# A change to a kernel

A Trainium2 kernel in raw Bass. Each change is traced through the code before it is run; then its result is given, and at the end why.

## The inputs

From the reference program:

~~~python
kernel_name = 'mk_adaln_ffn_d2_seqx_r8_1b1389'
~~~

The reference program's inputs, by name, type and shape:

~~~text
x: float32 [64, 32, 512]
itok_B_8_3872: int32 [64]
itok_B_3_7: int32 [64]
L0_cond_log_dt: float32 [32]
L0_cond_C: float32 [32, 64, 2]
L0_cond_log_A_real: float32 [32, 64]
L0_cond_A_imag: float32 [32, 64]
L0_cond_D: float32 [32]
L0_ffn_W_gate: float32 [1376, 512]
L0_ffn_W_up: float32 [1376, 512]
L0_ffn_W_down: float32 [512, 1376]
L1_cond_weight: float32 [8, 512, 512]
L1_ffn_route_w: float32 [8, 512]
L1_ffn_A: float32 [8, 16, 512]
L1_ffn_Bw: float32 [8, 512, 16]
~~~

## The kernel

This version passes the check below. Parts that the changes do not touch are left out, as marked.

~~~python
from contextlib import ExitStack
import concourse.bass as bass
from concourse import mybir
ALU = mybir.AluOpType
ACT = mybir.ActivationFunctionType
F32 = mybir.dt.float32
F32R = mybir.dt.float32r
I32 = mybir.dt.int32
AX_X = mybir.AxisListType.X
P = 128
B, H, L = 64, 32, 512
N_STATE = 64
D_FF = 1376
E, R = 8, 16
C = L // P
F = -(-D_FF // P)
ER = E * R
Z = E + ER
NA = 16
NB = L // NA
TOK = B * H
TILE = 512
NT = TOK // TILE
ND = NT // 2
BT = TILE // H
BD = 2 * BT
G = TILE // P
HALF = TILE // 2
GB = P // H
# ... lines 30 to 42 left out
W_A11, W_A12, W_A22, W_S1, W_S2, W_S3, W_S4 = range(7)
Y_B11, Y_B21, Y_B22, Y_T1, Y_T2, Y_T3, Y_T4 = range(7)
# ... lines 45 to 50 stand in the diff
        at = [16512]
        def sb(name, shape, dt, off=None):
            size = 4
            for n in shape[1:]:
                size *= n
            if off is None:
                off, at[0] = at[0], at[0] + -(-size // 32) * 32
            return nc.alloc_sbuf_tensor_at(name, shape, dt, offset=off)
# ... lines 59 to 61 left out
        def sem(name):
            return ctx.enter_context(nc.semaphore(name))
        def ps(name):
            return ctx.enter_context(nc.psum_tensor(name, [P, 512], F32))
        MBYTES = GB * C * Z * 4
        AWBYTES = C * Z * 4
        r_y, r_uy, r_h = region(57344), region(H * 1024 + 512), region(14 * 2048)
        r_whi, r_wlo = region(14336), region(14336)
        r_st, r_sum = region(8192), region(8192)
        r_t, r_x = region(7 * 2048), region(8192)
        r_mb, r_wht = region(MBYTES), region(5120)
# ... lines 73 to 75 left out
        h_a = sb("h_a", [P, 8, TILE], F32, r_uy)
        h_b = sb("h_b", [P, 14, TILE], F32, r_h)
# ... lines 78 to 87 left out
        hs_hi = [sb("hs_hi0", [P, TILE], F32R, r_whi + 7168), sb("hs_hi1", [P, TILE], F32R, r_whi + 11264)]
        hs_lo = [sb("hs_lo0", [P, TILE], F32R, r_whi + 9216), sb("hs_lo1", [P, TILE], F32R, r_wlo + 11264)]
        r_ds = region(4096)
        ds = [sb("ds0", [P, 2, L], F32R, r_ds), sb("ds1", [P, 2, L], F32R, r_wlo + 7168),
# ... lines 92 to 97 stand in the diff
        mb1 = sb("mb1", [P, GB, C, Z], F32, r_t)
        mb2 = sb("mb2", [P, GB, C, Z], F32, r_uy + 24576)
        mby = [sb(f"mby{i}", [P, GB, C, Z], F32, r_y + i * MBYTES) for i in range(6)]
        wht_hi = sb("wht_hi", [P, TILE], F32R, r_wht)
        wht_lo = sb("wht_lo", [P, TILE], F32R, r_wht + 2048)
# ... lines 103 to 139 left out
        bk = [ps(f"bk{i}") for i in range(8)]
        sum_ps, rest_ps, odd_ps = [bk[0], bk[1]], bk[2], [bk[3], bk[4]]
        s_ps, z_ps = bk[6], bk[7]
        conv_ps = [bk[0], bk[1], bk[3], bk[4]]
# ... lines 144 to 153 stand in the diff
        we_part = [sem(f"we_part{i}") for i in range(C)]
        we_half = [sem(f"we_half{i}") for i in range(2)]
        we_in = [sem(f"we_in{e}") for e in range(E)]
        ut_in = sem("ut_in")
        toep_in = [sem(f"toep_in{i}") for i in range(4)]
        stage_in = [sem(f"stage_in{i}") for i in range(2)]
        wd_in = [sem(f"wd_in{i}") for i in range(2)]
        x1_in = [sem(f"x1_in{i}") for i in range(2)]
# ... lines 162 to 170 left out
        k_done, k_ready, mask_done, ids_done = sem("k_done"), sem("k_ready"), sem("mask_done"), sem("ids_done")
# ... lines 172 to 174 left out
        sums_done, whi_done, wlo_done = sem("sums_done"), sem("whi_done"), sem("wlo_done")
        p1_done, p2_done, p3_done, p4_done = sem("p1_done"), sem("p2_done"), sem("p3_done"), sem("p4_done")
        p5_done, p6_done, p7_done = sem("p5_done"), sem("p6_done"), sem("p7_done")
        p1_copied, base_copied, both_copied = sem("p1_copied"), sem("base_copied"), sem("both_copied")
        gate_e_done, gate_o_done, up_o_done = sem("gate_e_done"), sem("gate_o_done"), sem("up_o_done")
        silu_e_done, silu_o_done = sem("silu_e_done"), sem("silu_o_done")
# ... lines 181 to 186 stand in the diff
        o_done, out_ready, route = sem("o_done"), sem("out_ready"), sem("route")
        end_x1, end_zs, end_wh, end_wht_ps = sem("end_x1"), sem("end_zs"), sem("end_wh"), sem("end_wht_ps")
        end_wht, end_whtlo, end_o, end_out = sem("end_wht"), sem("end_whtlo"), sem("end_o"), sem("end_out")
        def over(i, n):
            return small[:, i, :].unsqueeze(2).to_broadcast([P, H, n])
        def index(k, n):
            return con[:, k:k + n].unsqueeze(1).to_broadcast([P, H, n])
# ... lines 194 to 199 left out
        def y_raw(d, block, heads):
            odd, low = {Y_B11: (0, 0), Y_B21: (0, 1), Y_B22: (1, 1), None: (1, 0)}[block]
# ... lines 202 to 215 left out
        def part_count(d, f, part):
            return PARTS * (d * F + f) + part
        def left_step(eng, m):
            t, f = divmod(m, F)
            if f == F - 1:
                eng.wait_ge(chunk_done, C * (t + 1))
            else:
                eng.wait_ge(step_done, t * (F - 1) + f + 1)
        def free_step(eng, m):
            t, f = divmod(m, F)
            if t % 2 == 0 and f < 2:
# ... lines 227 to 242 stand in the diff
            if t == 1:
# ... lines 244 to 250 left out
        block = ctx.enter_context(nc.Block())
        @block.sync
        def _(sp):
# ... lines 254 to 294 left out
            def load_toep(pair):
                if pair >= 4:
                    sp.wait_ge(conv_done, pair - 3)
                sp.dma_start(toep[:, pair % 4, :, :],
                             bass.AP(k_dram, pair * 2 * KROW + 1, [[1, P], [KROW, 2], [1, L]])).then_inc(toep_in[pair % 4], 16)
# ... lines 300 to 305 stand in the diff
                sp.dma_start(ds_dram[f], wd_pair[:, :, :].rearrange("p i d -> p (i d)").bitcast(F32)).then_inc(ds_out, 16)
            def load_ds(m):
                d, j = divmod(m, 2 * F)
                if j == 0 and d:
                    left_step(sp, 2 * F - 1)
                if j == 1:
                    sp.wait_ge(p3_done, d * F + F - 1)
                if j in (2, 3):
                    sp.wait_ge(wlo_done, part_count(d, F - 1, PART_D))
                if j >= 4:
                    left_step(sp, m - 4)
                if m < F:
# ... lines 318 to 323 stand in the diff
                for c in range(C):
                    sp.wait_ge(out_ready, t * C + c + 1)
                    sp.dma_start(out[t * C + c], x1[t % 2][:, c, :]).then_inc(out_done, 16)
# ... lines 327 to 341 left out
            for f in range(F):
                if f == F - 1:
                    load_ds(0)
# ... lines 345 to 350 stand in the diff
                    load_w(0, f + 4)
            load_ds(1)
# ... lines 353 to 362 left out
            for f in range(4, F):
                load_w(1, f)
# ... lines 365 to 379 stand in the diff
                a, k = divmod(i, 2)
                sp.wait_ge(end_out, i + 1)
                sp.dma_start(out[last + 2 * k:last + 2 * k + 2, :, a * HALF:(a + 1) * HALF].rearrange("c p d -> p c d"),
# ... lines 383 to 404 left out
        def dve_route(dve, t, p):
            dve.wait_ge(z_done, t * G + 2 * p + 2)
            dve_pick(dve, t * 2 + p, z_ps)
            if t or p:
                dve.wait_ge(wht_ps, t * 2 + p)
            dve_weigh(dve, z_ps).then_inc(wh_done, 1)
        def dve_wht(dve, t):
            dve.wait_ge(wht_done, t + 1)
            if t:
                dve.wait_ge(o_done, t * C)
            dve.tensor_tensor(wht_lo[:, :], s_ps[:, :], wht_hi[:, :].bitcast(F32), ALU.subtract).then_inc(whtlo_done, 1)
        def dve_out(dve, t, c):
            dve.wait_ge(o_done, t * C + c + 1)
            dve.tensor_tensor(x1[t % 2][:, c, :], [z_ps, s_ps][c % 2][:, :], x1[t % 2][:, c, :], ALU.add).then_inc(out_ready, 1)
        def dve_x1(dve, t, c):
            dve.wait_ge(chunk_done, t * C + c + 1)
# ... lines 421 to 432 stand in the diff
            if step == "route":
                dve.wait_ge(end_zs, a + 1)
                dve_pick(dve, t * 2 + a, end_z[a])
# ... lines 436 to 442 left out
            if step == "out":
                dve.wait_ge(end_o, 2 * a + k + 1)
                rows, sums_ = (v.rearrange("p (c h b) -> p c h b", c=2, h=H) for v in
# ... lines 446 to 501 left out
        def dve_gate_up(dve, d):
            for f in range(F + 1):
                n, b = d * F + f, 2 * d * F
                ahead = f < F - 1 and (d or f)
                if f >= 2:
                    dve_odd_h(dve, n - 2, f - 2)
                if f >= 1:
                    dve_odd_up(dve, n - 1, f - 1)
                if f == F:
                    dve_even_gate(dve, n - 1, f - 1)
                if ahead:
# ... lines 513 to 519 stand in the diff
                    dve_out(dve, 0, 2 * f + 1)
                if d and f in (3, 6):
                    dve_route(dve, 1, (f - 3) // 3)
                if d and f == 7:
                    dve_wht(dve, 1)
                if d and f in (8, 9):
                    dve_out(dve, 1, 2 * (f - 8))
                    dve_out(dve, 1, 2 * (f - 8) + 1)
                if ahead:
                    dve_split_w(dve, d, f + 1, PART_C)
                    dve_split_w(dve, d, f + 1, PART_B)
                if f >= 1:
                    dve_odd_gate(dve, n - 1, f - 1)
                if d == 0 and f == 2:
                    dve.wait_ge(b2hi_done, 1)
                    dve.tensor_tensor(b2_lo[:, :], b2_raw[:, :], b2_hi[:, :].bitcast(F32), ALU.subtract).then_inc(b2lo_done, 1)
                if ahead:
# ... lines 537 to 543 stand in the diff
            dve_odd_h(dve, d * F + F - 1, F - 1)
        def dve_y1(dve, i):
# ... lines 546 to 552 left out
        def dve_down(dve, t):
            for f in range(2 if t % 2 == 0 else 0, F):
                if t % 2 and f == 1:
                    dve_x1(dve, t - 1, 0)
                    dve_x1(dve, t - 1, 1)
                dve_split_step(dve, t * F + f)
                if t % 2 and f in (1, 2):
                    dve_x1(dve, t - 1, f + 1)
                if t == 0:
                    for i in range(2 * (f - 2), 2 * (f - 1)):
                        dve_y1(dve, i)
# ... lines 564 to 578 stand in the diff
                dve_x1(dve, 1, 1)
                dve_split_w(dve, 1, 0, PART_C)
                dve_x1(dve, 1, 2)
                dve_x1(dve, 1, 3)
                dve_split_w(dve, 1, 0, PART_B)
                dve_split_w(dve, 1, 0, PART_D)
        def dve_s4d(dve):
            count = {s4d: 0, s4d_em: 0}
            def step(chain, ins):
# ... lines 588 to 718 left out
        def _(dve):
# ... lines 720 to 738 left out
            for pair in range(PAIRS):
                q, s = divmod(pair, 4)
                dve.wait_ge(conv_done, pair + 1)
                for k in range(2):
                    last = dve.tensor_tensor(uy[:, :, 2 * pair + k, :, :].rearrange("p d c b -> p d (c b)"),
# ... lines 744 to 755 left out
            for block, splits in ((Y_T1, 1), (Y_T2, 1), (Y_T3, 2), (Y_T4, 3)):
                dve_t(dve, 0, 3, block)
# ... lines 758 to 768 stand in the diff
            act.wait_ge(wht_ps, 2 * t + 2)
            if t:
                act.wait_ge(o_done, t * C)
            act.activation(wht_hi[:, :], s_ps[:, :], ACT.Copy).then_inc(wht_done, 1)
# ... lines 773 to 789 left out
        def act_split_y(act, d, q, i):
            heads, block = y_heads(d, q), Y_ORDER[i]
# ... lines 792 to 798 left out
        def act_split_wd(act, f):
# ... lines 800 to 802 left out
            act.activation(wd_pair[:, 0, :], wd_raw[:, f % 2, :], ACT.Copy).then_inc(wdhi_done, 1)
        def act_split_step(act, m):
            t, f = divmod(m, F)
            s = m % 2
# ... lines 807 to 812 stand in the diff
                ahead = f < F - 1 and (d or f)
                if f >= 1:
                    act.wait_ge(p7_done, n)
                    if n > 1:
                        act.wait_ge(up_o_done, n - 1)
# ... lines 818 to 825 stand in the diff
                        act.wait_ge(gate_e_done, n)
                    act.activation(p1_sb[:, :], sum_ps[f % 2][:, :], ACT.Copy).then_inc(p1_copied, 1)
# ... lines 828 to 835 left out
                if f < F:
# ... lines 837 to 839 left out
                    act.activation(base_sb[f % 2][:, :], sum_ps[f % 2][:, :], ACT.Copy).then_inc(base_copied, 1)
                if ahead:
                    act_split_w(act, d, f + 1, PART_B)
                    act_split_w(act, d, f + 1, PART_D)
                if d == 0 and f == 2:
                    act.wait_ge(b2_in, 16)
# ... lines 846 to 856 stand in the diff
                if t == 0:
                    for i in range((f - 2) * 10 // 9, (f - 1) * 10 // 9):
# ... lines 859 to 866 stand in the diff
        def copy_aw(act, e):
# ... lines 868 to 870 left out
            for k in range(2):
                last = act.activation(aw_sb[:, e % 4, 2 * k:2 * k + 2, :].rearrange("p c z -> p (c z)"),
# ... lines 873 to 875 left out
        def _(act):
# ... lines 877 to 898 left out
            act.activation(k_sb[:, H // 2:H, :].rearrange("a h b -> a (h b)"), k_ps[1][0:NA, :], ACT.Copy).then_inc(k_copied, 1)
            for e in range(5, E):
                copy_aw(act, e)
            for f in range(2):
                for part in (PART_A, PART_C, PART_B, PART_D):
                    act_split_w(act, 0, f, part)
# ... lines 905 to 914 stand in the diff
                act.wait_ge(o_done, (NT - 1) * C)
                act.activation(wht_hi[:, tok], [s_ps, z_ps][a][:, 0:HALF], ACT.Copy).then_inc(end_wht, 1)
        @block.gpsimd
        def _(pool):
# ... lines 919 to 926 left out
            def blocks_of_w(d, f):
                n, s = d * F + f, f % 2
                a11, a12, a21, a22 = (stage[:, s, g, 2 * P * k:2 * P * (k + 1)] for g in range(2) for k in range(2))
                pool.wait_ge(stage_in[s], stage_count(d, f))
                if n >= 2:
                    was = (d, f - 2) if f >= 2 else (0, F - 1 - f)
                    pool.wait_ge(wlo_done, part_count(*was, PART_D))
                pool.tensor_tensor(sums[:, s, 0, :], a21, a22, ALU.add).then_inc(s_step, 1)
                pool.wait_ge(s_step, 2 * n + 1)
                pool.tensor_tensor(sums[:, s, 1, :], sums[:, s, 0, :], a11, ALU.subtract).then_inc(s_step, 1)
# ... lines 937 to 942 stand in the diff
                    b = t * BT + g * GB + j
                    e = pool.value_load(id_row[0:1, b:b + 1], min_val=0, max_val=E - 1)
                    pool.dma_start(slot[:, j, :, :], aw_dram[:, bass.ds(e * (C * Z), C * Z)].rearrange("p (c z) -> p c z", c=C)).then_inc(arrived, 16)
# ... lines 946 to 955 left out
                blocks_of_y(q)
# ... lines 957 to 968 stand in the diff
            gather(0, 2)
            pool.wait_ge(z_done, 2)
            gather(0, 3)
            for f in range(F):
# ... lines 973 to 976 left out
                if f in (3, 4):
                    pool.wait_ge(z_done, G + f - 2)
                    gather(1, f - 1)
            pool.wait_ge(z_done, 2 * G)
# ... lines 981 to 1000 stand in the diff
                b = first + i * GB
                last = pe.transpose(rows.rearrange("p (h b) -> p b h", h=H)[:, b:b + GB, :], wh[:, i, :], ident)
            return last
        def pe_expand(pe, c, out_ps, tok, start):
            d = slice(c * P, (c + 1) * P)
            pe.matmul(out_ps, b2_hi[:, d], wht_hi[:, tok], start=start, stop=False, skip_group_check=True)
            pe.matmul(out_ps, b2_hi[:, d], wht_lo[:, tok], start=False, stop=False, skip_group_check=True)
# ... lines 1008 to 1014 stand in the diff
                    pe.wait_ge(aw_copied, E)
            if g == 2:
                pe.wait_ge(wh_done, t * 2 + 1)
            pe_z(pe, t, g, z_ps, range(C)).then_inc(z_done, 1)
        def pe_wht(pe, t, p):
            pe.wait_ge(wh_done, t * 2 + p + 1)
            if p == 0 and t:
                pe.wait_ge(out_ready, t * C)
            pe_turn(pe, s_ps[:, :], 2 * p * GB).then_inc(wht_ps, 1)
        def pe_out(pe, t, c):
            if c == 0:
                pe.wait_ge(b2lo_done, 1)
                pe.wait_ge(whtlo_done, t + 1)
            if c >= 2:
                pe.wait_ge(out_ready, t * C + c - 1)
            pe_expand(pe, c, [z_ps, s_ps][c % 2][:, :], slice(0, TILE), True).then_inc(o_done, 1)
# ... lines 1031 to 1043 stand in the diff
            if step == "wht":
                pe.wait_ge(end_wh, a + 1)
                pe.wait_ge(out_ready, t * C)
                pe_turn(pe, [s_ps, z_ps][a][:, 0:HALF], 0).then_inc(end_wht_ps, 1)
            if step == "out":
                if k == 0:
                    pe.wait_ge(end_whtlo, a + 1)
                for i in range(2):
                    last = pe_expand(pe, 2 * k + i, end_bank(a, k)[:, i * HALF:(i + 1) * HALF], tok, i == 0)
                last.then_inc(end_o, 1)
# ... lines 1054 to 1143 left out
        def pe_down_bank(pe, t, i):
# ... lines 1145 to 1154 left out
            else:
                if i == 0:
                    pe.wait_ge(h_e_done, n)
                if i == 1:
                    pe.wait_ge(gate_o_done, n)
                if i >= 2:
                    pe.wait_ge(x1_done, (t - 1) * C + i - 1)
        def pe_down(pe, t):
# ... lines 1163 to 1181 stand in the diff
                        pe_down_bank(pe, t, c)
                    last = pe_down_chunk(pe, m, c, banks[c][:, :], slice(0, TILE), f == 0, f == F - 1)
                    if f == F - 1:
# ... lines 1185 to 1190 stand in the diff
            def aw(e):
                if e >= 2:
                    pe.wait_ge(we_in[e], 16)
                    pe.wait_ge(aw_copied, e - 1)
                for ic in range(C):
# ... lines 1196 to 1199 left out
                    for oc in range(C):
                        last = pe.matmul(aw_ps[e % 2][ic // 2][:, (ic % 2) * Z:(ic % 2 + 1) * Z],
# ... lines 1202 to 1220 left out
            def conv(pair, s):
                pe.wait_ge(toep_in[s], (pair - s) * 4 + 16)
                pe.wait_ge(y_done, pair - 3 + Y_FREE)
                for k in range(2):
                    cols = conv_ps[s][:, k * C * B:(k + 1) * C * B].rearrange("p (d x) -> p d x", d=ND)
                    for i in range(C):
                        last = pe.matmul(cols[:, :, i * BD:C * BD], toep[:, s, k, i * P:(i + 1) * P],
                                         uy[:, :, bass.ds(pair * 2 + k, 1), 0:C - i, :].rearrange("p d o c b -> p d (o c b)"),
                                         start=(k == 0 and i == 0), stop=(i == C - 1), skip_group_check=True)
                last.then_inc(conv_done, 1)
            with pe.Fori(0, PAIRS // 4) as i:
# ... lines 1232 to 1241 stand in the diff
    import numpy as np
    import concourse.bacc as bacc
# ... lines 1244 to 1285 left out
~~~

## The check

Each version is built for the chip and then run in the instruction-level simulator with its race detector on. The run must end, and the outputs must be finite and agree with the reference within bounds. A version can fail by a data race, a semaphore race, a deadlock, NaN or inf, wrong values, a read of memory that it has not written, or a refusal by the build. The simulator fills memory that was never written with NaN and refuses most reads of bytes that still belong to an earlier tile. The race detector takes semaphore waits and drains, with what follows from them, as order. Queue order serves between TensorE's matmuls and transposes, except in the row-tile case below; on another engine it does not order a compute instruction's write after an earlier compute instruction's read, whatever the distance. It also counts as data races, when nothing orders them, two engines on one PSUM bank and 32-partition quadrant, reads included; two matmuls from different row tiles of one tiling mode into one bank and quadrant; and two Pool instructions in which different Q7 cores both read or both write the same 16 partitions, the cores being counted from each operand's start partition. A wait on an engine's compute instruction covers its earlier compute instructions. Most reads of SBUF or PSUM bytes last written under another tensor's name are refused, padding included.

## Change 1, to the kernel above

~~~diff
--- before.py
+++ after.py
@@ -45,6 +45,18 @@
 Y_ORDER = (Y_B11, Y_T1, Y_T2, Y_B21, Y_T3, Y_T4, Y_B22)
 PART_A, PART_C, PART_B, PART_D = 1, 2, 3, 4
 PARTS = 4
+DOWN = ([("sum", "B11", "A11", g) for g in range(3)] + [("rest", "B21", "A12", g) for g in range(2)]
+        + [("sum", "T2", "S2", g) for g in range(3)] + [("rest", "B21", "A12", 2)] + [("sum", "T3", "S3", g) for g in range(3)]
+        + [("rest", "L11", "A11", None), ("sum", "L11", "A21", None)] + [("sum", "T4", "A22", g) for g in range(3)]
+        + [("odd", "T1", "S1", g) for g in range(3)] + [("odd", "L12", "A21", None), ("odd", "L12", "S3", None)]
+        + [("odd", "B22", "S4", g) for g in range(3)])
+DOWN_PAIRS = {0: (1, 2), 1: (0, 3), 2: (4,), None: (5,)}
+DOWN_H = list(dict.fromkeys((h, g) for _, h, _, g in DOWN))
+DOWN_T = [("T1", 0), ("T3", 0), ("T1", 1), ("T3", 1), ("T1", 2), ("T3", 2), ("T2", 0), ("T2", 1), ("T2", 2),
+          ("T4", 0), ("T4", 1), ("T4", 2)]
+DOWN_X = [(2, 0, 0), (7, 1, 0), (11, 1, 2), (12, 0, 0), (16, 0, 2), (20, 1, 2)]
+DOWN_UNIT = [sum(len(DOWN_PAIRS[g]) for _, _, _, g in DOWN[:i]) for i in range(len(DOWN) + 1)]
+SLOTS = 8
 def build(nc, params, consts, d_skip, lens, ids, ut, xt, wgu, wd, we, ra, b2, out):
     ctx = ExitStack()
     with ctx:
@@ -92,6 +104,13 @@
               sb("ds2", [P, 2, L], F32R, r_st), sb("ds3", [P, 2, L], F32R, r_st + 4096)]
         wd_raw = sb("wd_raw", [P, 2, L], F32, r_x)
         wd_pair = sb("wd_pair", [P, 2, L], F32R, r_x + 4096)
+        ws_raw = sb("ws_raw", [P, 4, 2, 2 * P], F32, r_mb)
+        ws = sb("ws", [P, 4, 2, 2 * P], F32R, r_mb)
+        dh_hi = [sb(f"dh_hi{i}", [P, 2, TILE], F32R, o) for i, o in enumerate((r_sum, r_whi + 7168, r_whi))]
+        dh_lo = [sb(f"dh_lo{i}", [P, 2, TILE], F32R, o) for i, o in enumerate((r_sum + 4096, r_wlo + 7168, r_wlo))]
+        t2 = [sb("t2_0", [P, 2, TILE], F32, r_t + 8704), sb("t2_1", [P, 2, TILE], F32, r_y + 53248)]
+        dw = [sb(f"dw{i}", [P, 2, 2 * P], F32R, o) for i, o in enumerate((r_ds, r_ds + 2048, r_st, r_st + 2048, r_st + 4096, r_st + 6144,
+                                                                        r_whi + 11264, r_wlo + 11264))]
         x1 = [sb("x1_0", [P, C, TILE], F32, r_x), sb("x1_1", [P, C, TILE], F32, r_uy + 16384)]
         out_half = sb("out_half", [P, 4, 2, HALF], F32, r_uy + 57344)
         mb0 = sb("mb0", [P, GB, C, Z], F32, r_mb)
@@ -144,10 +163,12 @@
         aw_ps = [[bk[2], bk[5]], [bk[6], bk[7]]]
         k_ps = conv_ps[0:2]
         down_even, down_odd = [bk[5], bk[1], bk[4], bk[2]], [bk[0], bk[3], bk[5], bk[1]]
+        down_ps = {"sum": (bk[5], bk[1]), "rest": (bk[4], bk[2]), "odd": (bk[0], bk[3])}
         end_z = [bk[2], bk[4]]
         k_dram = nc.dram_tensor("k_dram", [H, KROW], F32)
         aw_dram = nc.dram_tensor("aw_dram", [P, E * C * Z], F32)
         ds_dram = nc.dram_tensor("ds_dram", [F, P, 2 * L], F32)
+        ws_dram = nc.dram_tensor("ws_dram", [6, P, 4 * L], F32)
         par_in, con_in, ra_in, b2_in = sem("par_in"), sem("con_in"), sem("ra_in"), sem("b2_in")
         zeros_done = sem("zeros_done")
         rows_in, k_copied = sem("rows_in"), sem("k_copied")
@@ -181,6 +202,10 @@
         h_e_done, h_o_done = sem("h_e_done"), sem("h_o_done")
         hshi_done, hslo_done, wdhi_done, wdlo_done = sem("hshi_done"), sem("hslo_done"), sem("wdhi_done"), sem("wdlo_done")
         step_done, chunk_done = sem("step_done"), sem("chunk_done")
+        ws_step, ws_sums, ws_hi, ws_lo, ws_out = sem("ws_step"), sem("ws_sums"), sem("ws_hi"), sem("ws_lo"), sem("ws_out")
+        dw_in = [sem(f"dw_in{i}") for i in range(SLOTS)]
+        dt_done, dhhi_done, dhlo_done, down_done, down_added = (sem("dt_done"), sem("dhhi_done"), sem("dhlo_done"), sem("down_done"),
+                                                                sem("down_added"))
         x1_done = sem("x1_done")
         z_done, wh_done, wht_ps, wht_done = sem("z_done"), sem("wh_done"), sem("wht_ps"), sem("wht_done")
         whtlo_done, b2hi_done, b2lo_done = sem("whtlo_done"), sem("b2hi_done"), sem("b2lo_done")
@@ -227,16 +252,37 @@
                 eng.wait_ge(p3_done, (t // 2) * F + F - 1)
             else:
                 left_step(eng, m - 2)
+        def down_h(block, g):
+            if block == "T2":
+                return t2[g % 2][:, 0:len(DOWN_PAIRS[g]), :]
+            if g is None:
+                i = 12 + ("L11", "L12").index(block)
+                return h_b[:, i:i + 1, :]
+            i = {"B11": 0, "T1": 0, "B12": 1, "T3": 1, "B21": 2, "T4": 2, "B22": 3}[block]
+            if g == 2:
+                return h_b[:, 8 + i:9 + i, :]
+            return [h_a, h_b][g][:, 0:8, :].rearrange("p (n k) t -> p n k t", k=4)[:, :, i, :]
+        def h_made(eng, odd, second, g):
+            f = F - 1 if g is None else 2 * max(DOWN_PAIRS[g]) + second
+            eng.wait_ge(h_o_done if odd else h_e_done, F + f + 1)
+        def t_count(block, g):
+            return DOWN_T.index((block, g)) + 1
+        def lo_count(block, g):
+            return DOWN_H.index((block, g)) + 1
+        def left_h(eng, j):
+            last = max(i for i, (_, h, _, g) in enumerate(DOWN) if (h, g) == DOWN_H[j])
+            eng.wait_ge(down_done, 2 * last + 2)
         def ds_at(m):
             d, j = divmod(m, 2 * F)
             return j % 4, 16 * (d * (6 if j % 4 < 2 else 5) + j // 4 + 1)
-        END_X1 = [(0, slice(0, BT)), (1, slice(0, BT)), (2, slice(0, BT)), (3, slice(0, BT // 2)), (3, slice(BT // 2, BT))]
+        END_X1 = [(0, slice(0, BT)), (1, slice(0, BT // 2)), (1, slice(BT // 2, BT))]
+        END_CHUNKS = (2, 3, 0, 1)
         END_DVE = [("route", 0, 0), ("route", 1, 0), ("wht", 0, 0), ("wht", 1, 0),
                    ("out", 0, 0), ("out", 0, 1), ("out", 1, 0), ("out", 1, 1)]
-        END_PE = [("z", 0, 0), ("z", 1, 0), ("wht", 0, 0), ("warm", 0, 0), ("wht", 1, 0),
+        END_PE = [("z", 0, 0), ("z", 1, 0), ("z", 0, 1), ("z", 1, 1), ("wht", 0, 0), ("warm", 0, 0), ("wht", 1, 0),
                   ("out", 0, 0), ("out", 0, 1), ("out", 1, 0), ("out", 1, 1)]
         def end_bank(a, k):
-            return down_odd[2 * a + k]
+            return down_ps[("sum", "odd")[a]][k]
         def group_mb(t, g):
             if t == 0:
                 return [mb0, mb1][g % 2], [mb0_in, mb1_in][g % 2], 64 * (g // 2 + 1)
@@ -300,6 +346,7 @@
             def load_wd(f):
                 if f >= 2:
                     sp.wait_ge(wdlo_done, f - 1)
+                    sp.wait_ge(ws_sums, f // 2)
                 sp.dma_start(wd_raw[:, f % 2, :], wd[f]).then_inc(wd_in[f % 2], 16)
             def store_wd(f):
                 sp.wait_ge(wdlo_done, f + 1)
@@ -318,6 +365,31 @@
                     sp.wait_ge(ds_out, 16 * (m + 1))
                 slot, _ = ds_at(m)
                 sp.dma_start(ds[slot][:, :, :].rearrange("p i d -> p (i d)").bitcast(F32), ds_dram[m % F]).then_inc(ds_in[slot], 16)
+            def store_ws(p):
+                sp.wait_ge(ws_lo, p + 1)
+                sums_ = slice(0, 4) if p < 5 else slice(2, 3)
+                sp.dma_start(ws_dram[p].rearrange("p (s k) -> p s k", s=4)[:, sums_, :],
+                             ws[:, sums_, :, :].rearrange("p s i d -> p s (i d)").bitcast(F32)).then_inc(ws_out, 16)
+            def load_dw(step):
+                _, _, block, g = DOWN[step]
+                for i, p in enumerate(DOWN_PAIRS[g]):
+                    u = DOWN_UNIT[step] + i
+                    if u >= SLOTS:
+                        was = max(n for n in range(len(DOWN)) if DOWN_UNIT[n] <= u - SLOTS)
+                        sp.wait_ge(down_done, 2 * was + 2)
+                    elif u < 2:
+                        left_step(sp, 2 * F - 1)
+                    elif u < 6:
+                        sp.wait_ge(wlo_done, part_count(1, F - 1 if u < 4 else F - 2, PART_D))
+                    else:
+                        sp.wait_ge(p3_done, 2 * F - 1)
+                    if block[0] == "A":
+                        half = slice(2 * P * (block[1] == "2"), 2 * P * (block[1] == "2") + 2 * P)
+                        weights = ds_dram[2 * p + (block[2] == "2")].rearrange("p (i d) -> p i d", i=2)[:, :, half]
+                    else:
+                        n = int(block[1]) - 1
+                        weights = ws_dram[p].rearrange("p (s i d) -> p s i d", s=4, i=2)[:, n, :, :]
+                    sp.dma_start(dw[u % SLOTS][:, :, :].bitcast(F32), weights).then_inc(dw_in[u % SLOTS], 16)
             def load_x(t):
                 sp.dma_start(x1[t % 2][:, :, :], xt[t * C:(t + 1) * C].rearrange("c p d -> p c d")).then_inc(x1_in[t % 2], 16)
             def store(t):
@@ -345,6 +417,8 @@
                     load_ds(2)
                     load_ds(3)
                 store_wd(f)
+                if f % 2 or f == F - 1:
+                    store_ws(f // 2)
                 if f + 2 < F:
                     load_wd(f + 2)
                 if f + 4 < F:
@@ -365,15 +439,14 @@
                 if f == 6:
                     sp.wait_ge(out_done, 16 * C)
                     load_x(2)
-            load_ds(2 * F)
-            load_ds(2 * F + 2)
-            load_ds(2 * F + 3)
-            load_ds(2 * F + 1)
+            sp.wait_ge(ws_out, 16 * 6)
+            for step in range(5):
+                load_dw(step)
             store(1)
             sp.wait_ge(out_done, 16 * 2 * C)
             load_x(3)
-            for m in range(2 * F + 4, NT * F):
-                load_ds(m)
+            for step in range(5, len(DOWN)):
+                load_dw(step)
             store(2)
             last = NT * C - C
             for i in range(4):
@@ -421,12 +494,97 @@
             dve.wait_ge(x1_in[t % 2], 16 * (t // 2 + 1))
             x = x1[t % 2][:, c, :]
             dve.tensor_tensor(x, [down_even, down_odd][t % 2][c][:, :], x, ALU.add).then_inc(x1_done, 1)
-        def dve_end_x1(dve):
-            for c, seq in END_X1:
-                dve.wait_ge(chunk_done, (NT - 1) * C + c + 1)
-                dve.wait_ge(x1_in[1], 16 * 2)
-                x, down = (v.rearrange("p (h b) -> p h b", b=BT)[:, :, seq] for v in (x1[1][:, c, :], down_odd[c][:, :]))
-                dve.tensor_tensor(x, down, x, ALU.add).then_inc(end_x1, 1)
+        def dve_end_x1(dve, c, seq):
+            dve.wait_ge(down_done, 2 * len(DOWN) - 3 * (1 - c))
+            dve.wait_ge(down_added, 4)
+            x, down = (v.rearrange("p (h b) -> p h b", b=BT)[:, :, seq] for v in (x1[1][:, c, :], down_ps["odd"][c][:, :]))
+            dve.tensor_tensor(x, down, x, ALU.add).then_inc(end_x1, 1)
+        def dve_down_x1(dve, n):
+            step, t, first_ = DOWN_X[n]
+            if n == 3:
+                dve.wait_ge(down_added, 2)
+            if n == 5:
+                dve.wait_ge(down_added, 6)
+            for c in range(2):
+                dve.wait_ge(down_done, 2 * step + c + 1)
+                dve.wait_ge(x1_in[t], 16 * 2)
+                x = x1[t][:, first_ + c, :]
+                dve.tensor_tensor(x, down_ps[DOWN[step][0]][c][:, :], x, ALU.add).then_inc(down_added, 1)
+        def dve_down_t(dve, block, g):
+            if block == "T1":
+                dve.wait_ge(dhlo_done, lo_count("B11", g))
+                h_made(dve, 1, 0, g)
+                left, right = "B12", "B11"
+            if block == "T3":
+                dve.wait_ge(dt_done, t_count("T1", g))
+                h_made(dve, 1, 1, g)
+                left, right = "B22", "B12"
+            if block == "T2":
+                dve.wait_ge(dt_done, t_count("T1", g))
+                h_made(dve, 1, 1, g)
+                if g == 0:
+                    dve.wait_ge(h_o_done, 2 * F)
+                if g == 1:
+                    dve.wait_ge(p3_done, 2 * F)
+                if g == 2:
+                    dve.wait_ge(dhlo_done, lo_count("T2", 0))
+                    dve.wait_ge(dt_done, t_count("T4", 0))
+                left, right = "B22", "T1"
+            if block == "T4":
+                dve.wait_ge(dt_done, t_count("T2", g))
+                dve.wait_ge(dhlo_done, lo_count("B21", g))
+                left, right = "B21", "T2"
+            dve.tensor_tensor(down_h(block, g), down_h(left, g), down_h(right, g), ALU.subtract).then_inc(dt_done, 1)
+        def dve_down_lo(dve, j):
+            block, g = DOWN_H[j]
+            n = len(DOWN_PAIRS[g])
+            dve.wait_ge(dhhi_done, j + 1)
+            dve.tensor_tensor(dh_lo[j % 3][:, 0:n, :], down_h(block, g), dh_hi[j % 3][:, 0:n, :].bitcast(F32), ALU.subtract).then_inc(dhlo_done, 1)
+        def dve_split_ws(dve, p):
+            sums_ = slice(0, 4) if p < 5 else slice(2, 3)
+            dve.wait_ge(ws_hi, p + 1)
+            dve.tensor_tensor(ws[:, sums_, 1, :], ws_raw[:, sums_, 1, :], ws[:, sums_, 0, :].bitcast(F32), ALU.subtract).then_inc(ws_lo, 1)
+        def dve_down_pairs(dve):
+            dve_down_lo(dve, 2)
+            dve_down_t(dve, "T1", 2)
+            dve_down_t(dve, "T3", 2)
+            dve_down_lo(dve, 3)
+            dve_down_t(dve, "T2", 0)
+            dve_down_t(dve, "T2", 1)
+            dve_down_lo(dve, 4)
+            dve_down_lo(dve, 5)
+            dve_down_x1(dve, 0)
+            dve_down_t(dve, "T4", 0)
+            dve_down_lo(dve, 6)
+            dve_down_t(dve, "T2", 2)
+            dve_down_lo(dve, 7)
+            dve_down_t(dve, "T4", 1)
+            dve_down_lo(dve, 8)
+            dve_down_t(dve, "T4", 2)
+            dve_down_lo(dve, 9)
+            dve_down_x1(dve, 1)
+            for j in (10, 11, 12):
+                dve_down_lo(dve, j)
+            dve_down_x1(dve, 2)
+            dve_down_lo(dve, 13)
+            dve_down_lo(dve, 14)
+            dve_down_x1(dve, 3)
+            for j in (15, 16, 17):
+                dve_down_lo(dve, j)
+            dve_down_x1(dve, 4)
+            for j in (18, 19, 20):
+                dve_down_lo(dve, j)
+            dve_route(dve, 2, 0)
+            dve_down_x1(dve, 5)
+            dve_down_lo(dve, 21)
+            dve_route(dve, 2, 1)
+            dve_down_lo(dve, 22)
+            dve_end_x1(dve, *END_X1[0])
+            dve_wht(dve, 2)
+            for c in range(C):
+                dve_out(dve, 2, c)
+            for c, seq in END_X1[1:]:
+                dve_end_x1(dve, c, seq)
         def dve_end(dve, step, a, k):
             t = NT - 1
             tok, ds, seq = slice(a * HALF, (a + 1) * HALF), slice(2 * k, 2 * k + 2), slice(a * BT // 2, (a + 1) * BT // 2)
@@ -513,7 +671,11 @@
                     dve_split_w(dve, d, f + 1, PART_A)
                 if f >= 1:
                     dve_even_h(dve, n - 1, f - 1)
-                if f == F:
+                if f == F and d:
+                    dve_down_lo(dve, 1)
+                    dve_down_t(dve, "T1", 1)
+                    dve_down_t(dve, "T3", 1)
+                elif f == F:
                     dve_split_step(dve, b + 1)
                 if d and f in (0, 1):
                     dve_out(dve, 0, 2 * f)
@@ -537,7 +699,13 @@
                     dve_split_w(dve, d, f + 1, PART_D)
                 if d == 0 and f < F:
                     dve_split_wd(dve, f)
-                if f == F - 1:
+                    if f % 2 or f == F - 1:
+                        dve_split_ws(dve, f // 2)
+                if f == F - 1 and d:
+                    dve_down_lo(dve, 0)
+                    dve_down_t(dve, "T1", 0)
+                    dve_down_t(dve, "T3", 0)
+                elif f == F - 1:
                     dve_split_step(dve, b)
                 if f < F - 1:
                     dve_even_gate(dve, n, f)
@@ -564,15 +732,12 @@
                 if t == 1 and f in (0, 2, 3):
                     for i in ((18,), None, (19,), (20, 21))[f]:
                         dve_y1(dve, i)
-                if t % 2 and f == 4:
-                    dve_route(dve, t - 1, 0)
-                if t == 1 and f == 8 or t == 3 and f == 6:
-                    dve_route(dve, t - 1, 1)
-                if t == 1 and f == 10 or t == 3 and f == 8:
-                    dve_wht(dve, t - 1)
-                if t == 3 and f in (9, 10):
-                    dve_out(dve, 2, 2 * (f - 9))
-                    dve_out(dve, 2, 2 * (f - 9) + 1)
+                if t and f == 4:
+                    dve_route(dve, 0, 0)
+                if t and f == 8:
+                    dve_route(dve, 0, 1)
+                if t and f == 10:
+                    dve_wht(dve, 0)
             if t == 1:
                 dve_split_w(dve, 1, 0, PART_A)
                 dve_x1(dve, 1, 0)
@@ -758,11 +923,11 @@
                 for i in range(ready, ready + splits):
                     dve_split_y(dve, 0, 3, i)
                 ready += splits
-            for d in range(ND):
-                dve_gate_up(dve, d)
-                dve_down(dve, 2 * d)
-                dve_down(dve, 2 * d + 1)
-            dve_end_x1(dve)
+            dve_gate_up(dve, 0)
+            dve_down(dve, 0)
+            dve_down(dve, 1)
+            dve_gate_up(dve, 1)
+            dve_down_pairs(dve)
             for step, a, k in END_DVE:
                 dve_end(dve, step, a, k)
         def act_wht(act, t):
@@ -807,6 +972,30 @@
             free_step(act, m)
             act.wait_ge(h_o_done if t % 2 else h_e_done, (t // 2) * F + f + 1)
             act.activation(hs_hi[s][:, :], h_at(f, t % 2), ACT.Copy).then_inc(hshi_done, 1)
+        def act_split_ws(act, p):
+            sums_ = slice(0, 4) if p < 5 else slice(2, 3)
+            act.wait_ge(ws_sums, p + 1)
+            if p:
+                act.wait_ge(ws_out, 16 * p)
+            act.activation(ws[:, sums_, 0, :], ws_raw[:, sums_, 1, :], ACT.Copy).then_inc(ws_hi, 1)
+        def act_down_hi(act, j):
+            block, g = DOWN_H[j]
+            if j >= 3:
+                left_h(act, j - 3)
+            elif j:
+                act.wait_ge(p3_done, 2 * F - 2 + j)
+            else:
+                act.wait_ge(wlo_done, part_count(1, F - 1, PART_D))
+            if block[0] == "T":
+                act.wait_ge(dt_done, t_count(block, g))
+            else:
+                h_made(act, block in ("L12", "B22"), block in ("B21", "B22"), g)
+            n = len(DOWN_PAIRS[g])
+            act.activation(dh_hi[j % 3][:, 0:n, :], down_h(block, g), ACT.Copy).then_inc(dhhi_done, 1)
+        def act_down_pairs(act):
+            for j in range(2, len(DOWN_H)):
+                act_down_hi(act, j)
+            act_wht(act, 2)
         def act_gate_up(act, d):
             for f in range(F + 1):
                 n = d * F + f
@@ -818,8 +1007,10 @@
                     act.activation(both_sb[:, :], sum_ps[(f - 1) % 2][:, :], ACT.Copy).then_inc(both_copied, 1)
                     act.wait_ge(gate_e_done, n)
                     act.activation(gate_e[:, :], gate_e[:, :], ACT.Silu).then_inc(silu_e_done, 1)
-                if f == F:
-                    act_split_step(act, 2 * d * F + 1)
+                if f == F and d:
+                    act_down_hi(act, 1)
+                elif f == F:
+                    act_split_step(act, 1)
                 if f < F:
                     act.wait_ge(p1_done, n + 1)
                     if n:
@@ -846,11 +1037,15 @@
                     act.activation(b2_hi[:, :], b2_raw[:, :], ACT.Copy).then_inc(b2hi_done, 1)
                 if d == 0 and f < F:
                     act_split_wd(act, f)
+                    if f % 2 or f == F - 1:
+                        act_split_ws(act, f // 2)
                 if f >= 1:
                     act.wait_ge(gate_o_done, n)
                     act.activation(gate_o[:, :], gate_o[:, :], ACT.Silu).then_inc(silu_o_done, 1)
-                if f == F - 1:
-                    act_split_step(act, 2 * d * F)
+                if f == F - 1 and d:
+                    act_down_hi(act, 0)
+                elif f == F - 1:
+                    act_split_step(act, 0)
         def act_down(act, t):
             for f in range(2 if t % 2 == 0 else 0, F):
                 act_split_step(act, t * F + f)
@@ -859,8 +1054,8 @@
                         act_split_y(act, 1, i // 7, i % 7)
                 if t == 1 and f < 4:
                     act_split_y(act, 1, 1, f + 3)
-                if t == 1 and f == 10 or t == 3 and f == 8:
-                    act_wht(act, t - 1)
+                if t == 1 and f == 10:
+                    act_wht(act, 0)
             if t == 1:
                 for part in (PART_A, PART_C, PART_B, PART_D):
                     act_split_w(act, 1, 0, part)
@@ -905,10 +1100,11 @@
             for q in range(4):
                 for i in range(len(Y_ORDER) if q < 3 else 4):
                     act_split_y(act, 0, q, i)
-            for d in range(ND):
-                act_gate_up(act, d)
-                act_down(act, 2 * d)
-                act_down(act, 2 * d + 1)
+            act_gate_up(act, 0)
+            act_down(act, 0)
+            act_down(act, 1)
+            act_gate_up(act, 1)
+            act_down_pairs(act)
             for a in range(2):
                 tok = slice(a * HALF, (a + 1) * HALF)
                 act.wait_ge(end_wht_ps, a + 1)
@@ -937,6 +1133,22 @@
                 pool.tensor_tensor(sums[:, s, 2, :], a11, a21, ALU.subtract)
                 pool.wait_ge(s_step, 2 * n + 2)
                 pool.tensor_tensor(sums[:, s, 3, :], a12, sums[:, s, 1, :], ALU.subtract).then_inc(sums_done, 1)
+            def sums_of_wd(p):
+                a11, a21, a12, a22 = (wd_raw[:, i, 2 * P * k:2 * P * (k + 1)] for i in range(2) for k in range(2))
+                s1, s2, s3, s4 = (ws_raw[:, i, 1, :] for i in range(4))
+                for f in (2 * p, 2 * p + 1)[:F - 2 * p]:
+                    pool.wait_ge(wd_in[f % 2], 16 * (f // 2 + 1))
+                if p:
+                    pool.wait_ge(ws_out, 16 * p)
+                if p == 5:
+                    pool.tensor_tensor(s3, a11, a21, ALU.subtract).then_inc(ws_sums, 1)
+                    return
+                pool.tensor_tensor(s1, a21, a22, ALU.add).then_inc(ws_step, 1)
+                pool.wait_ge(ws_step, 2 * p + 1)
+                pool.tensor_tensor(s2, s1, a11, ALU.subtract).then_inc(ws_step, 1)
+                pool.tensor_tensor(s3, a11, a21, ALU.subtract)
+                pool.wait_ge(ws_step, 2 * p + 2)
+                pool.tensor_tensor(s4, a12, s2, ALU.subtract).then_inc(ws_sums, 1)
             def gather(t, g):
                 slot, arrived, _ = group_mb(t, g)
                 for j in range(GB):
@@ -957,12 +1169,16 @@
             pool.wait_ge(ylo_done, Y0_ALL)
             for f in range(2, F):
                 blocks_of_w(0, f)
-                if f == 4:
-                    pool.wait_ge(ids_done, 1)
+                if f == 2:
                     for i in range(4):
                         pool.wait_ge(aw_out[i], 16)
                     pool.wait_ge(aw_out_late, 16)
-                    gather(0, 0)
+                if f % 2 == 0:
+                    sums_of_wd(f // 2 - 1)
+            sums_of_wd(5)
+            pool.wait_ge(ids_done, 1)
+            pool.wait_ge(ws_out, 16 * 6)
+            gather(0, 0)
             pool.wait_ge(h_o_done, F)
             gather(0, 1)
             pool.wait_ge(z_done, 1)
@@ -981,20 +1197,20 @@
             gather(2, 0)
             pool.wait_ge(p3_done, 2 * F)
             gather(2, 1)
-            for m, t, g in ((3, 2, 2), (6, 2, 3), (F + 1, 3, 0), (F + 3, 3, 1), (F + 5, 3, 2), (F + 7, 3, 3)):
+            for step, t, g in ((2, 2, 2), (5, 2, 3), (9, 3, 0), (11, 3, 1), (14, 3, 2), (17, 3, 3)):
                 if (t, g) == (3, G - 1):
                     pool.wait_ge(h_o_done, 2 * F)
-                left_step(pool, 2 * F + m)
+                pool.wait_ge(down_done, 2 * step + 2)
                 gather(t, g)
-        def pe_z(pe, t, g, bank, chunks):
+        def pe_z(pe, t, g, bank, chunks, order=tuple(range(C))):
             mb, arrived, count = group_mb(t, g)
-            if 0 in chunks:
+            if order[0] in chunks:
                 pe.wait_ge(arrived, count)
             for c in chunks:
                 rows = x1[t % 2][:, c, :].rearrange("p (h b) -> p b h", b=BT)
                 for j in range(GB):
                     last = pe.matmul(bank[H * j:H * j + H, (g % 2) * 256:(g % 2) * 256 + Z], rows[:, g * GB + j, :], mb[:, j, c, :],
-                                     start=(g % 2 == 0 and c == 0), stop=(c == C - 1), tile_position=(0, H * j), skip_group_check=True)
+                                     start=(g % 2 == 0 and c == order[0]), stop=(c == order[-1]), tile_position=(0, H * j), skip_group_check=True)
             return last
         def pe_turn(pe, rows, first):
             for i in range(2):
@@ -1008,7 +1224,10 @@
             return pe.matmul(out_ps, b2_lo[:, d], wht_hi[:, tok], start=False, stop=True, skip_group_check=True)
         def pe_logits(pe, t, g):
             if g == 0:
-                pe.wait_ge(x1_done, t * C + C)
+                if t == 2:
+                    pe.wait_ge(down_added, 10)
+                else:
+                    pe.wait_ge(x1_done, t * C + C)
                 if t:
                     pe.wait_ge(out_ready, t * C)
                 else:
@@ -1031,13 +1250,16 @@
         def pe_end(pe, step, a, k):
             t = NT - 1
             tok = slice(a * HALF, (a + 1) * HALF)
+            if step == "z23":
+                pe.wait_ge(down_added, 12)
+                for g in (2 * a, 2 * a + 1):
+                    pe_z(pe, t, g, end_z[a], END_CHUNKS[:2], END_CHUNKS)
             if step == "z":
-                pe.wait_ge(x1_done, t * C)
-                for c in range(C):
-                    pe.wait_ge(end_x1, c + 1 if c < C - 1 else C + a)
-                    for g in (2 * a, 2 * a + 1):
-                        last = pe_z(pe, t, g, end_z[a], (c,))
-                last.then_inc(end_zs, 1)
+                pe.wait_ge(end_x1, 2 + a if k else 1)
+                for g in (2 * a, 2 * a + 1):
+                    last = pe_z(pe, t, g, end_z[a], (k,), END_CHUNKS)
+                if k:
+                    last.then_inc(end_zs, 1)
             if step == "warm":
                 for _ in range(WARM_PRODUCTS):
                     pe.matmul(end_bank(1, 1)[:, :], b2_hi[:, 0:P], b2_hi[:, :], start=True, stop=True, skip_group_check=True)
@@ -1163,19 +1385,16 @@
             banks = [down_even, down_odd][t % 2]
             for f in range(F):
                 m = t * F + f
-                if t % 2 and f == 3:
-                    pe_logits(pe, t - 1, 0)
-                    pe_logits(pe, t - 1, 1)
-                if t == 1 and f == 6 or t == 3 and f == 5:
-                    pe_wht(pe, t - 1, 0)
-                if t == 1 and f == 7 or t == 3 and f == 5:
-                    pe_logits(pe, t - 1, 2)
-                    pe_logits(pe, t - 1, 3)
-                if t == 1 and f == 9 or t == 3 and f == 7:
-                    pe_wht(pe, t - 1, 1)
-                if t == 3 and f in (8, 9):
-                    pe_out(pe, 2, 2 * (f - 8))
-                    pe_out(pe, 2, 2 * (f - 8) + 1)
+                if t and f == 3:
+                    pe_logits(pe, 0, 0)
+                    pe_logits(pe, 0, 1)
+                if t and f == 6:
+                    pe_wht(pe, 0, 0)
+                if t and f == 7:
+                    pe_logits(pe, 0, 2)
+                    pe_logits(pe, 0, 3)
+                if t and f == 9:
+                    pe_wht(pe, 0, 1)
                 pe_step_ready(pe, m)
                 for c in range(C):
                     if f == 0:
@@ -1185,6 +1404,52 @@
                         last.then_inc(chunk_done, 1)
                 if f < F - 1:
                     last.then_inc(step_done, 1)
+        def pe_down_step(pe, step, chunks):
+            bank, block, _, g = DOWN[step]
+            j = DOWN_H.index((block, g))
+            hi, lo = dh_hi[j % 3], dh_lo[j % 3]
+            n = len(DOWN_PAIRS[g])
+            pe.wait_ge(dhlo_done, j + 1)
+            for c in chunks:
+                free = {0: ((x1_done, C + 3), (h_e_done, 2 * F - 1)), 3: ((gate_o_done, 2 * F - 1), (gate_e_done, 2 * F)),
+                        17: ((h_e_done, 2 * F), (gate_o_done, 2 * F)), 5: ((down_added, 1), (down_added, 2)),
+                        9: ((down_added, 3), (down_added, 4)), 13: ((down_added, 5), (down_added, 6)),
+                        21: ((down_added, 11), (down_added, 12))}.get(step)
+                if free:
+                    pe.wait_ge(*free[c])
+                for i in range(n):
+                    u = DOWN_UNIT[step] + i
+                    if c == 0:
+                        pe.wait_ge(dw_in[u % SLOTS], 16 * (u // SLOTS + 1))
+                    w, first_ = dw[u % SLOTS], step in (0, 3, 17) and i == 0
+                    out_ps, d = down_ps[bank][c][:, :], slice(c * P, (c + 1) * P)
+                    pe.matmul(out_ps, w[:, 0, d], hi[:, i, :], start=first_, stop=False, skip_group_check=True)
+                    pe.matmul(out_ps, w[:, 0, d], lo[:, i, :], start=False, stop=False, skip_group_check=True)
+                    last = pe.matmul(out_ps, w[:, 1, d], hi[:, i, :], start=False, stop=True, skip_group_check=True)
+                last.then_inc(down_done, 1)
+        def pe_down_pairs(pe):
+            for step in range(19):
+                pe_down_step(pe, step, range(2))
+            pe_logits(pe, 2, 0)
+            pe_logits(pe, 2, 1)
+            pe_down_step(pe, 19, range(2))
+            pe_down_step(pe, 20, range(2))
+            pe_wht(pe, 2, 0)
+            pe_logits(pe, 2, 2)
+            pe_logits(pe, 2, 3)
+            pe_down_step(pe, 21, range(2))
+            for step in (22, 23, 24):
+                pe_down_step(pe, step, (0,))
+            pe_wht(pe, 2, 1)
+            pe_down_step(pe, 22, (1,))
+            pe_out(pe, 2, 0)
+            pe_out(pe, 2, 1)
+            pe_down_step(pe, 23, (1,))
+            pe_out(pe, 2, 2)
+            pe_out(pe, 2, 3)
+            pe_end(pe, "z23", 0, 0)
+            pe_end(pe, "z23", 1, 0)
+            pe_down_step(pe, 24, (1,))
         @block.tensor
         def _(pe):
             pe.sem_inc(y_done, Y_FREE)
@@ -1232,10 +1497,11 @@
                 pe.wait_ge(ut_in, i * 16 + 16)
                 for s in range(4):
                     conv(i * 4 + s, s)
-            for d in range(ND):
-                pe_gate_up(pe, d)
-                pe_down(pe, 2 * d)
-                pe_down(pe, 2 * d + 1)
+            pe_gate_up(pe, 0)
+            pe_down(pe, 0)
+            pe_down(pe, 1)
+            pe_gate_up(pe, 1)
+            pe_down_pairs(pe)
             for step, a, k in END_PE:
                 pe_end(pe, step, a, k)
 def kernel(**inputs):
~~~

### Trace

1. Hunks in order.
- Constants: tables DOWN (25 steps), DOWN_PAIRS, DOWN_H, DOWN_T (12), DOWN_X, DOWN_UNIT, SLOTS.
- Buffers: ws_raw/ws on r_mb, dh_hi/dh_lo, t2, and dw0..7 over ds, st and the whi/wlo tails.
- PSUM and DRAM: down_ps names banks 5,1 / 4,2 / 0,3; ws_dram is new.
- Semaphores: ws_*, dw_in, dt_done, dhhi_done, dhlo_done, down_done, down_added.
- Helpers down_h, h_made, t_count, lo_count, left_h; END tables; end_bank.
- SP: load_wd waits on ws_sums; store_ws and load_dw are added; the load_ds calls for t=2,3 go.
- DVE: dve_down_x1, dve_down_t, dve_down_lo, dve_split_ws, dve_down_pairs; dve_gate_up's tail for d=1; dve_down kept for t=0,1 only.
- ACT: act_split_ws, act_down_hi, act_down_pairs.
- Pool: sums_of_wd; gathers wait on down_done.
- PE: pe_z order, pe_logits, pe_end z/z23, pe_down_step, pe_down_pairs.

2. Is the algebra right? The steps are 0-2 B11·A11, 3-4 B21·A12, 5-7 T2·S2, 8 B21·A12, 9-11 T3·S3, 12-13 L11, 14-16 T4·A22, 17-19 T1·S1, 20-21 L12, 22-24 B22·S4. After step 7 "sum" holds P1+P6, which goes to x1[1] chunks 0,1. After step 11 it adds T3·S3 and goes to x1[1] chunks 2,3. T4 is `B21 - T2`, so adding T4·A22 has the right sign for x1[0] chunks 2,3. For the odd last pair, L12·A21 followed by L12·S3, with `s3 = a11 - a21`, gives L12·A11. The formulas agree.

3. Are ws sums well formed? `a11, a21, a12, a22` take i=0,k=0; i=0,k=1; i=1,k=0; i=1,k=1. At p=0 Pool waits for wd_in[0] and wd_in[1] at 16. s1 and s2 are steps 1 and 2; s3 is ordered before s4 on the same queue and `ws_sums` covers it. At p=5 only f=10 is waited for and only s3 is written; store_ws takes `slice(2, 3)`. ws_step counts 2p+1 and 2p+2 match.

4. Does the ws loop cycle? load_wd(2) waits for ws_sums 1, which needs wd 0 and 1, loaded already. load_wd(3) waits for 3//2 = 1. store_ws(0) is issued at f=1 after ws_lo 1; DVE gives that in dve_split_ws(0) at its f=1, after ACT's ws_hi. Pool computes sums_of_wd(0) at its f=2, after blocks_of_w(0, 2), which needs PART_D of f=0 split. SP at f=1 waits for ws_lo 1 before load_w(0, 5); Pool's f=2 needs stage for w 2, loaded earlier by the preloads. No cycle appears there in the printed lines.

5. ws_raw and ws share bytes under two names. ws_raw is written and read only in row [.,1,.] by Pool and ACT, then DVE writes ws row 1 in place. The next Pool write waits for ws_out 16p, that is after the store. ACT reads ws_raw[:, .,1,.] last written by Pool under ws_raw, so names agree.

6. The activation chain for the down pairs. DOWN_H in order: 0-2 B11 g0..2; 3,4 B21 g0,g1; 5-7 T2 g0..2; 8 B21 g2; 9-11 T3; 12 L11; 13-15 T4; 16-18 T1; 19 L12; 20-22 B22. dve_down_lo is called for 0 at f=F-1, 1 at f=F, then 2 to 22 in order. That count is consistent with dhlo_done and dhhi_done.

7. dt_done is a plain count, incremented once per dve_down_t, while waits use `t_count(block, g)` = DOWN_T index + 1. Does the issue order equal DOWN_T? DOWN_T is T1 0, T3 0, T1 1, T3 1, T1 2, T3 2, T2 0, T2 1, T2 2, T4 0, T4 1, T4 2. The calls are:
- gate_up f=F-1: T1 0 (1), T3 0 (2).
- gate_up f=F: T1 1 (3), T3 1 (4).
- dve_down_pairs: T1 2 (5), T3 2 (6), T2 0 (7), T2 1 (8), lo 4, lo 5, x1 0, T4 0 (9), lo 6, T2 2 (10), lo 7, T4 1 (11), lo 8, T4 2 (12).
So T4 0 comes before T2 2, while the table has them reversed.

8. What does that swap do? dve_down_t("T2", 2) executes, in the `g == 2` branch, `dve.wait_ge(dhlo_done, lo_count("T2", 0))`, which is 6: lo 0..5 have run, satisfied. Then `dve.wait_ge(dt_done, t_count("T4", 0))`. ("T4", 0) is at index 9, so the wait is for 10. Before this point dt_done has received 2+2+2+2+1 = 9. The tenth increment is attached to the very tensor_tensor behind this wait. dt_done is a name new in this diff, and its only incrementing line is the end of dve_down_t, called only from DVE. No other engine can raise it.

9. Recheck of the count, since all depends on it. dve_gate_up(dve, 0) takes the `elif` branches (`if f == F - 1 and d` is false), so it adds none. d=1 at f=F-1=10 adds two and at f=11 adds two. `dve_down_pairs` adds "T1",2, "T3",2, "T2",0, "T2",1 and "T4",0: five. The total is 9, against 10 required.

10. Can execution reach it, or stop earlier? x1 0 waits for down_done 5 and 6, from PE steps 0-2. Those need dhlo_done 3 and dw units 0-4, whose SP waits are gate/up events. T4 0 waits for dt_done 7 and dhlo_done 4, both met. lo 6 needs ACT j=6: left_h of j=3 is step 3, down_done 8, and PE step 3 needs dhlo 4 and gate semaphores; t_count("T2",1)=8 is met. So DVE arrives at T2 2 and stays. ACT j=7 waits for t_count("T2",2)=9, met by the T4 0 increment, so ACT would even read t2[0] too early: that is an unordered pair with DVE's write, but the write is never issued. PE stops at step 7 on dhlo_done 8, and SP and Pool stop on down_done.

11. Remaining places, briefly. Bank 5 at step 0 waits for x1_done 7, the reader of down_odd[2]. Step 17 on bank 0 waits for h_e_done 22, and bank 3 for gate_o_done 22. The x1[0] adds at DOWN_X 3 wait for down_added 2, and at 5 for 6. The z23 wait for down_added 12 matches six adds of two. The gathers into mb0 for t=0 wait for ws_out 96, so the stores of ws are finished. None of these shows an earlier fault; the left-out lines of pe_gate_up are unchanged.

12. Forecast: the DVE self-wait of dt_done at 10 with only 9 possible increments holds on every schedule, and it stops the run before any output of tiles 2 and 3. A possible data race on t2[0] by ACT's early read ranks behind, because the conflicting write never executes. An overlap race in the buffers is the remaining alternative. The run is expected to hang.

Verdict before the run: it deadlocks (chance of passing: 3 in 100).

### Result

The version deadlocked.

~~~text
DeadlockException: Deadlock detected!
simulate(): machine quiescent with 7 timeline(s) still parked — deadlock:
  Core 0: DVE waits for an instruction of its own.
  The program has branches, so an instruction said to be still to come may never run.
  Core 0: DVE is stuck at I-1581 (TensorTensor, kernel.py:537): dt_done (Sem211) is 9 and must be >= 10. DVE I-1581 (TensorTensor, kernel.py:537) would add 1, but DVE is stuck at it; 2 more instructions would add to it.
  Core 0: PE is stuck at I-5954 (EventSemaphore, just before kernel.py:1426): dhlo_done (Sem213) is 7 and must be >= 8. DVE I-1583 (TensorTensor, kernel.py:542) would add 1, but comes 1 instruction after I-1581, where DVE is stuck; 15 more instructions would add to it.
  Core 0: SP is stuck at I-456 (DMACopy, kernel.py:392): down_done (Sem214) is 14 and must be >= 16. PE I-5957 (Matmult, kernel.py:1428) would add 1, but comes 3 instructions after I-5954, where PE is stuck; 35 more instructions would add to it.
  Core 0: PL is stuck at I-3597 (TensorLoad, kernel.py:1156): down_done (Sem214) is 14 and must be >= 20. PE I-5957 (Matmult, kernel.py:1428) would add 1, but comes 3 instructions after I-5954, where PE is stuck; 35 more instructions would add to it.
  Core 0: ACT is stuck at I-2603 (EventSemaphore, just before kernel.py:994): down_done (Sem214) is 14 and must be >= 16. PE I-5957 (Matmult, kernel.py:1428) would add 1, but comes 3 instructions after I-5954, where PE is stuck; 35 more instructions would add to it.
~~~

## Trying a fix

Steps 7 to 9 found this: `dt_done` is 9 where DVE's T2 2 needs 10, the place that `DOWN_T` gives ("T4", 0). Listing ("T4", 0) before ("T2", 2) matches the calls, and also makes ACT's wait for T2 2 count 10.

~~~diff
--- before.py
+++ after.py
@@ -53,6 +53,6 @@
 DOWN_PAIRS = {0: (1, 2), 1: (0, 3), 2: (4,), None: (5,)}
 DOWN_H = list(dict.fromkeys((h, g) for _, h, _, g in DOWN))
-DOWN_T = [("T1", 0), ("T3", 0), ("T1", 1), ("T3", 1), ("T1", 2), ("T3", 2), ("T2", 0), ("T2", 1), ("T2", 2),
-          ("T4", 0), ("T4", 1), ("T4", 2)]
+DOWN_T = [("T1", 0), ("T3", 0), ("T1", 1), ("T3", 1), ("T1", 2), ("T3", 2), ("T2", 0), ("T2", 1), ("T4", 0),
+          ("T2", 2), ("T4", 1), ("T4", 2)]
 DOWN_X = [(2, 0, 0), (7, 1, 0), (11, 1, 2), (12, 0, 0), (16, 0, 2), (20, 1, 2)]
 DOWN_UNIT = [sum(len(DOWN_PAIRS[g]) for _, _, _, g in DOWN[:i]) for i in range(len(DOWN) + 1)]
~~~

T2 2 now waits for 9, already reached, and its own increment makes 10, which ACT j=7 and T4 2 await. Only `t_count` uses the table, so nothing else moves. The later chain of `down_done`, `dhlo_done` and `down_added` recounts without a cycle, ending at 47 and 50 for `dve_end_x1`. The remaining risk is a buffer or bank race in the last part, which the deadlock kept from running. A pass is likely. Chance of passing: 82 in 100.

The patched version passed the check.

The run confirms that the swapped table entries end the deadlock and that the rest of the down pairs, never reached before, passes in the checker; the patched version was not run on a chip. It cures the fault: T2 2 keeps its wait on T4 0, and ACT waits for the increment that T2 2 really gives. No wait is added or removed and no overlap is given up. No second place to mend shows.

## Why change 1 failed

Where one engine alone raises a counter, a wait for one of its increments must count at least to that increment's place in issue order, and an engine cannot pass a wait whose increment stands behind it in its own queue. By the Trainium skill the VectorE queue is strict FIFO, and only DVE's `dve_down_t` increments `dt_done`. A chip would hang too (not run).

Before the change there was no such counter: tiles 2 and 3 went through the split steps, which take values of h directly and wait on `h_e_done` and `h_o_done`.

With the entries swapped, the wait still protects T4 0's read of `t2[0]` before T2 2 overwrites it.

The trace in hindsight. Steps 7 and 8 decided it, by setting the call order beside `DOWN_T` and counting 9 against 10; the message gives the same 9 and 10. Step 10's halts of PE, SP and Pool match the message as well. It names no halt for ACT, which passed j=7 and stopped at j=10, where `left_h` of j=7 waits for `down_done` 16.

Two steps have a false sentence. Step 10 calls the SP waits for dw units 0-4 gate/up events; for units 0 and 1 `left_step(sp, 2 * F - 1)` waits for `chunk_done` 8, the end of tile 1's down product. That is earlier work on PE, so the forecast stands. Step 11 says "The x1[0] adds at DOWN_X 3 wait for down_added 2, and at 5 for 6"; entry 5 is `(20, 1, 2)`, an add into x1[1].

Step 10's early ACT read of `t2[0]` follows from the printed thresholds: count 9 was T4 0. The patched version lacks it, since `t_count("T2", 2)` is 10 there. Its pass settles the overlap doubt of step 12 for the checker. Step 4 leaned on left-out preload lines.

To carry over. When waits on a shared counter take their thresholds from an order table, list the calls that increment it in issue order and compare them entry by entry with the table, above all where an engine waits on its own counter.
